# A change to a kernel

A Trainium2 kernel in raw Bass for eight cores. Each change is traced through the code before it is run; then its result is given, and at the end why.

## The inputs

From the reference program:

~~~python
kernel_name = 'mk_metaformer_d1_conv_nhwc384_1a5eb8'
_drawn_inputs = setup_inputs
def setup_inputs(seed: int = 0):
    np.random.seed(seed)
    _w = jnp.asarray
    def _rec_inputs():
        import jax
        import jax.numpy as jnp
        _gk = jax.random.key(seed)
        x = -0.0005963 + 1.001 * jax.random.normal(jax.random.fold_in(_gk, 1), (8, 32, 32, 384), jnp.float32)
        return x
    x = _rec_inputs()
    def _L0_conv_setup():
        import jax, jax.numpy as jnp
        import numpy as np
        B, H, W, DIM = (8, 32, 32, 384)
        HEAD_DIM = 32
        NUM_HEADS = DIM // HEAD_DIM
        ATTN_DIM = NUM_HEADS * HEAD_DIM
        GP_NUM = 20
        key = jax.random.key(seed)
        k1, k2, k3, k4 = jax.random.split(key, 4)
        x = jax.random.normal(k1, (B, H, W, DIM), dtype=jnp.float32)
        W_qkv = jax.random.normal(k2, (DIM, 3 * ATTN_DIM), dtype=jnp.float32) * DIM ** (-0.5)
        gp_w = jax.random.normal(k3, (GP_NUM, DIM), dtype=jnp.float32) * DIM ** (-0.5)
        t_param = jnp.ones((1,), dtype=jnp.float32)
        W_proj = jax.random.normal(k4, (ATTN_DIM, DIM), dtype=jnp.float32) * ATTN_DIM ** (-0.5)
        return {'x': x, 'W_qkv': W_qkv, 'gp_w': gp_w, 't_param': t_param, 'W_proj': W_proj}
    _L0_conv_all = _L0_conv_setup()
    _L0_conv_in = {k: v for k, v in _L0_conv_all.items() if k in ('W_qkv', 'gp_w', 't_param', 'W_proj', )}
    del _L0_conv_all
    def _L0_ffn_setup():
        import jax, jax.numpy as jnp
        import numpy as np
        D_MODEL = 384
        D_FF = 1536
        key = jax.random.key(seed)
        k_x, k1, k2, k3, k4 = jax.random.split(key, 5)
        std = 0.02
        return {'x': jax.random.normal(k_x, (16, 2048, D_MODEL), dtype=jnp.float32), 'c_fc_1': std * jax.random.normal(k1, (1536, 32), dtype=jnp.float32), 'c_fc_2': std * jax.random.normal(k2, (1, 12), dtype=jnp.float32), 'c_proj_1': std * jax.random.normal(k3, (32, 1536), dtype=jnp.float32), 'c_proj_2': std * jax.random.normal(k4, (12, 1), dtype=jnp.float32)}
    _L0_ffn_all = _L0_ffn_setup()
    _L0_ffn_in = {k: v for k, v in _L0_ffn_all.items() if k in ('c_fc_1', 'c_fc_2', 'c_proj_1', 'c_proj_2', )}
    del _L0_ffn_all
    return {
        "x": x,
        "L0_conv_W_qkv": _L0_conv_in["W_qkv"],
        "L0_conv_gp_w": _L0_conv_in["gp_w"],
        "L0_conv_t_param": _L0_conv_in["t_param"],
        "L0_conv_W_proj": _L0_conv_in["W_proj"],
        "L0_ffn_c_fc_1": _L0_ffn_in["c_fc_1"],
        "L0_ffn_c_fc_2": _L0_ffn_in["c_fc_2"],
        "L0_ffn_c_proj_1": _L0_ffn_in["c_proj_1"],
        "L0_ffn_c_proj_2": _L0_ffn_in["c_proj_2"],
    }
def setup_inputs(seed=0):
    import zlib
    import numpy as np
    out = dict(_drawn_inputs(seed))
    spreads = {}
    factors = {'L0_conv_gp_w': 8.0,
     'L0_ffn_c_fc_1': 8.0,
     'L0_ffn_c_fc_2': 8.0,
     'L0_ffn_c_proj_1': 8.0,
     'L0_ffn_c_proj_2': 8.0}
    for name, (base, spread) in spreads.items():
        noise = np.random.default_rng([zlib.crc32(name.encode()), seed]).standard_normal(out[name].shape)
        drawn = base * np.exp(spread * noise) if base else spread * noise
        out[name] = jnp.asarray(drawn.astype(out[name].dtype))
    for name, factor in factors.items():
        out[name] = (out[name] * factor).astype(out[name].dtype)
    return out
~~~

## The kernel

This version passes the check below. Parts that the changes do not touch are left out, as marked.

~~~python
from contextlib import ExitStack
import concourse.bass as bass
from concourse import mybir
F32 = mybir.dt.float32
F32R = mybir.dt.float32r
ALU = mybir.AluOpType
ACT = mybir.ActivationFunctionType
X = mybir.AxisListType.X
P = 128
CORES = 8
TOK, DIM = 1024, 384
HEAD_DIM, GP_NUM, FF = 32, 20, 1536
HEADS = DIM // HEAD_DIM
HG = P // HEAD_DIM
GROUPS = HEADS // HG
KC = DIM // P
TT = TOK // P
CH = 512
NC = TOK // CH
KRON = 32
KIN = DIM // KRON
FB = FF // P
NT = HG * TT
SCALE = float(HEAD_DIM) ** -0.5
SPLIT = 3 * HEAD_DIM
AUG = SPLIT + 2
TILES = HEADS * TT
LAG = 13
AV_LAG = 2
AV_RUN = 2
RING, COPIES, VALUES, G_SLOTS = 6, 3, 4, 2
AV_PARTS = P // HEAD_DIM
AV_W = TOK // AV_PARTS
PIECES = 4
PIECE = TOK // PIECES
S_BANK, ST_BANK, GG_BANK, AV_BANK, SIDE_BANK = 0, 2, 4, 6, 7
CHUNK = 2
CHUNKS = TT // CHUNK
CW = CHUNK * P
TILE_BANKS = (0, 2)
Z_BANK, H_BANKS, P_BANK = 4, (1, 5, 6, 7), 3
PAIRS, HIDDEN = FB // 2, 12
WIDE = DIM + KRON
BY_HAND = 2
DRAIN = TILES - LAG
FILL = LAG - 1
assert FILL % 3 == 0
LOGIT_BANKS = (SIDE_BANK, AV_BANK)
WARM = (12, 4, 6)
QK0 = (("q", 0), ("k", 0), ("k", 1), ("q", 1))
def qk0_count(what, half):
    return QK0.index((what, half)) + 1
def qk0_bank(what, half):
    return 6 * half + (what == "k")
def xt_bank(t):
    return t if t < 6 else t - 4
def over(first, steps, pieces=6):
    return tuple(first + i * steps // pieces for i in range(pieces))
def every_other(first, steps, pieces=6):
    return tuple(first + 2 * (i * steps // pieces) for i in range(pieces))
def scores_first(s):
    return LAG < s <= TILES and s % 2 == 0
SIDE = [
    ("v", 0, 0, over(0, 2)), ("g", 0, 0, (2,)), ("g", 0, 1, (4,)), ("v", 0, 1, over(2, 4)),
    ("q", 1, 0, over(5, 4)), ("lse", 0, 0, (9,)), ("q", 1, 1, over(9, 4)), ("logit", 1, 0, (14,)), ("logit", 1, 1, (16,)),
    ("lse", 1, 0, (17,)), ("k", 1, 0, every_other(18, 2)), ("k", 1, 1, every_other(22, 2)), ("lse", 2, 0, (25,)),
    ("v", 1, 0, every_other(26, 3)), ("g", 1, 0, (32,)), ("lse", 3, 0, (33,)), ("g", 1, 1, (34,)),
    ("v", 1, 1, every_other(36, 3)), ("lse", 4, 0, (41,)), ("q", 2, 0, every_other(42, 2)),
    ("q", 2, 1, every_other(46, 2)), ("lse", 5, 0, (49,)), ("k", 2, 0, every_other(50, 2)),
    ("k", 2, 1, every_other(54, 2)), ("lse", 6, 0, (57,)), ("logit", 2, 0, (58,)), ("logit", 2, 1, (60,)),
    ("v", 2, 0, every_other(62, 2)), ("lse", 7, 0, (65,)), ("g", 2, 0, (66,)), ("g", 2, 1, (68,)),
    ("v", 2, 1, every_other(70, 2)), ("lse", 8, 0, (73,)),
    ("proj", 0, 0, (74, 74)), ("proj", 0, 1, (76, 76)), ("proj", 0, 2, (78, 78)), ("proj", 0, 3, (80, 80)), ("lse", 9, 0, (81,)),
    ("proj", 1, 4, (82, 82, 84, 84)), ("proj", 1, 5, (86, 86, 88, 88)), ("lse", 10, 0, (89,)),
    ("proj", 1, 6, (90, 90, 92, 92)), ("proj", 1, 7, (94, 94, 96, 96)), ("lse", 11, 0, (97,)),
    ("proj", 2, 0, (100, 100)), ("proj", 2, 1, (104, 104)),
]
W_PART_STEPS, FC1_AT = 7, 9
X_PART_AT, X_PART_STEPS = 18, 7
GW_EXP, GW_SUM, GW_NORM = (1, 18, 62), (2, 19, 63), (3, 20, 64)
FILL_TURNS = 6
SPLIT_FROM = {("q", 2): 48, ("k", 2): 52}
TAKE_Z, TAKE_MLP = (4, 9, 15), (8, 14, 20)
FOLDED = TT - CHUNK
PROJECT_AT, BACK_AT = (3, 5, 8), (11, 17, 23)
TURN_AT = {5: (2, 3), 10: (4,), 11: (5,), 16: (6,), 17: (7,)}
OUT_AT = {9: (0, 1, 2), 15: (3, 4, 5), 21: (6, 7, 8)}
STEPS = TILES + LAG + AV_LAG + 2
def s_bank(s):
    return (S_BANK, GG_BANK, ST_BANK)[s % 3] if s < FILL else S_BANK
def s_at(step):
    return [s for s in range(TILES) if (max(s - 2, 0) if s <= FILL else s - 1) == step]
def st_bank(j):
    return ST_BANK if j <= DRAIN else (ST_BANK, GG_BANK, S_BANK)[(j - 1 - DRAIN) % 3]
def gg_bank(j):
    return GG_BANK if j <= DRAIN else (GG_BANK, S_BANK, ST_BANK)[(j - DRAIN) % 3]
def side_turn(what, g, part):
    return [item[:3] for item in SIDE].index((what, g, part))
def shares():
    return [(g, t) for what, g, t, _ in SIDE if what == "proj"]
def share_of(g):
    return ((0,), (0, 1), (1,))[g]
def side_bank(turn):
    return AV_BANK if turn < FILL_TURNS and turn % 2 else SIDE_BANK
def turns_before(turn):
    return sum(side_bank(n) == side_bank(turn) for n in range(turn))
def side_done(what, g, part):
    return SIDE[side_turn(what, g, part)][3][-1] + 1
def split_step(what, g, piece):
    if g == 0:
        return side_done(what, g, piece // 2)
    return max(side_done(what, g, piece // 2) + 1 + piece % 2, SPLIT_FROM.get((what, g), 0) + piece)
def splits_at(step):
    return [(what, g, piece) for what in "qkg" for g in range(GROUPS) for piece in range(PIECES)
            if (g > 0 or what == "g") and split_step(what, g, piece) == step]
def metaformer_layer(nc, x, w_qkv, w_proj, w_proj_last, gp_blocks, t_param, fc1, fc2, p1, p2_blocks, p2, out):
    x_t = x.rearrange("(t p) c -> t p c", p=P)
    out_t = out.rearrange("(t p) c -> t p c", p=P)
    with ExitStack() as ctx:
        def sb(name, shape, dt=F32):
            return ctx.enter_context(nc.sbuf_tensor(name, shape, dt))
        def sem(name):
            return ctx.enter_context(nc.semaphore(name))
        wqkv = sb("wqkv", [P, GROUPS, 3, KC, P])
        wproj = sb("wproj", [P, KC, WIDE])
        gpb = sb("gpb", [P, GROUPS, HG * GP_NUM])
        fc1_s = sb("fc1_s", [P, FF], F32R)
        w_last = sb("w_last", [P, WIDE])
        f2_s = sb("f2_s", [P, KIN])
        p1_s = sb("p1_s", [P, FB, KRON])
        p2_s, p2_row = sb("p2_s", [P, DIM]), sb("p2_row", [P, KIN])
        f2_sum, f2_mean = sb("f2_sum", [P, 1]), sb("f2_mean", [P, 1])
        w_sum, w_mean = sb("w_sum", [P, KC]), sb("w_mean", [P, KC])
        ident = sb("ident", [P, P])
        fold, fold_half = sb("fold", [P, KRON]), sb("fold_half", [P, 2, KRON])
        tpar = sb("tpar", [P, 8])
        minus_half, minus_one = sb("minus_half", [P, 1]), sb("minus_one", [P, 1])
        eps1, eps2 = sb("eps1", [P, 1]), sb("eps2", [P, 1])
        y = sb("y", [P, TT, WIDE])
        xn_t = sb("xn_t", [P, KC, TOK])
        attn_t = sb("attn_t", [P, GROUPS, TOK])
        x_stats_s = sb("x_stats_s", [P, TT, 8])
        x_var, x_rstd = sb("x_var", [P, TT]), sb("x_rstd", [P, TT])
        y_stats_s = sb("y_stats_s", [P, TT, 8])
        ones = sb("ones", [P, (AUG - SPLIT) * HG * TOK // P])
        y_var, y_rstd = sb("y_var", [P, TT]), sb("y_rstd", [P, TT])
        z_s = sb("z_s", [P, CHUNKS, CW], F32R)
        mean_part = sb("mean_part", [P, TT])
        q_src, kg_src = sb("q_src", [P, TOK]), sb("kg_src", [P, TOK])
        q_hi, q_lo = sb("q_hi", [P, TOK], F32R), sb("q_lo", [P, TOK], F32R)
        k_hi, k_lo = sb("k_hi", [P, TOK], F32R), sb("k_lo", [P, TOK], F32R)
        g_hi, g_lo = sb("g_hi", [P, TOK], F32R), sb("g_lo", [P, TOK], F32R)
        q_st = sb("q_st", [AUG, HG, TOK], F32R)
        k_st = sb("k_st", [AUG, HG, TOK], F32R)
        ga_st = sb("ga_st", [SPLIT, G_SLOTS, TOK], F32R)
        gb_st = sb("gb_st", [SPLIT, G_SLOTS, TOK], F32R)
        gw = sb("gw", [P, NT, HEAD_DIM])
        gmax, gsum, grec = sb("gmax", [P, NT]), sb("gsum", [P, NT]), sb("grec", [P, NT])
        v_s = sb("v_s", [P, 2, TOK])
        neg_s = sb("neg_s", [P, COPIES, TOK])
        neg_max, row_sum = sb("neg_max", [P, TILES]), sb("row_sum", [P, TILES])
        log_sum, neg_lse = sb("log_sum", [P, TILES]), sb("neg_lse", [P, TILES])
        lse_hi, lse_lo = sb("lse_hi", [TT, P], F32R), sb("lse_lo", [TT, P], F32R)
        attn = sb("attn", [P, RING, TOK])
        csum, crec = sb("csum", [P, TILES]), sb("crec", [P, TILES])
        vc = sb("vc", [P, VALUES, HEAD_DIM])
        o_s = sb("o_s", [P, 2, AV_W])
        attn_flat = attn[:, :, :].rearrange("p r n -> p (r n)")
        xn = attn_flat[:, 0:TT * DIM].rearrange("p (t c) -> p t c", c=DIM)
        fc1_raw = attn_flat[:, TT * DIM:TT * DIM + FF]
        hidden_s = attn_flat[:, 0:HIDDEN * CH].rearrange("p (f n) -> p f n", n=CH)
        w_work = attn_flat[:, 0:3 * TOK]
        w_blocks = w_work[:, 0:KC * DIM].rearrange("p (k j i) -> p k j i", k=KC, i=KIN)
        w_rows = w_work[:, 0:KC * DIM].rearrange("p (a i) -> p a i", i=KIN)
        w_halves = w_work[:, KC * DIM:KC * DIM + 6 * KC * KRON].rearrange("p (a i) -> p a i", i=6)
        w_thirds = w_work[:, KC * DIM + 6 * KC * KRON:KC * DIM + 9 * KC * KRON].rearrange("p (a i) -> p a i", i=3)
        w_pair = w_work[:, KC * DIM + 9 * KC * KRON:KC * DIM + 10 * KC * KRON]
        z4 = g_hi[:, :].rearrange("p (t r j) -> p t r j", r=P // KRON, j=KRON)
        x_work = wqkv[:, 0, :, :, :].rearrange("p w k n -> p (w k n)")
        x_blocks = x_work[:, 0:DIM].rearrange("p (j i) -> p j i", i=KIN)
        x_halves = x_work[:, DIM:DIM + 6 * KRON].rearrange("p (j i) -> p j i", i=6)
        x_thirds = x_work[:, DIM + 6 * KRON:DIM + 9 * KRON].rearrange("p (j i) -> p j i", i=3)
        x_pair = x_work[:, DIM + 9 * KRON:DIM + 10 * KRON]
        part_s = q_src[:, 0:2 * WIDE].rearrange("p (i c) -> p i c", c=WIDE)
        mlp_part = o_s
        spread = kg_src[:, 0:2 * DIM].rearrange("p (i j k) -> p i j k", i=2, k=KIN)
        ps = ctx.enter_context(nc.psum_tensor("ps", [P, 8, CH], F32))
        def wide(bank):
            return ps[:, bank:bank + NC, :].rearrange("p a n -> p (a n)")
        x_loaded = [sem(f"x_loaded{i}") for i in range(TT)]
        qk0_in, qkv_in, v_in, fc1_in = sem("qk0_in"), sem("qkv_in"), sem("v_in"), sem("fc1_in")
        gp_in, weights_in, t_in = sem("gp_in"), sem("weights_in"), sem("t_in")
        last_attn = [sem(f"last_attn{c}") for c in range(AV_PARTS)]
        last_in, centred_ok, x_part_ok, x_part_step = (
            sem("last_in"), sem("centred_ok"), sem("x_part_ok"), sem("x_part_step"))
        first_in, wproj_in, w_part_step, wide_ok = sem("first_in"), sem("wproj_in"), sem("w_part_step"), sem("wide_ok")
        ident_ok, const_ok, ones_ok = sem("ident_ok"), sem("const_ok"), sem("ones_ok")
        t_neg, t_exp, t_act, t_dve, fc1_ok = sem("t_neg"), sem("t_exp"), sem("t_act"), sem("t_dve"), sem("fc1_ok")
        x_stat, x_var_ok, x_rstd_ok, xn_ok, xt_mm, xt_ok = (
            sem("x_stat"), sem("x_var_ok"), sem("x_rstd_ok"), sem("xn_ok"), sem("xt_mm"), sem("xt_ok"))
        qk0_mm, qk0_hi, qk0_lo, q0_whole = sem("qk0_mm"), sem("qk0_hi"), sem("qk0_lo"), sem("q0_whole")
        logit0_mm, logit0_ok = sem("logit0_mm"), sem("logit0_ok")
        side_mm, side_free, alt_free = sem("side_mm"), sem("side_free"), sem("alt_free")
        split_hi, q_split, k_split, g_split = sem("split_hi"), sem("q_split"), sem("k_split"), sem("g_split")
        stacked = [sem(f"stacked{h}") for h in range(HG)]
        g_stacked = [sem(f"g_stacked{h}") for h in range(G_SLOTS)]
        g_exp, g_rec, g_ok = sem("g_exp"), sem("g_rec"), sem("g_ok")
        s_mm, s_max, s_exp, s_log, lse_ok, lse_hi_ok = (
            sem("s_mm"), sem("s_max"), sem("s_exp"), sem("s_log"), sem("lse_ok"), sem("lse_hi_ok"))
        lse_in = [sem(f"lse_in{h}") for h in range(HG)]
        st_mm, st_exp, gg_mm, a_ok = sem("st_mm"), sem("st_exp"), sem("gg_mm"), sem("a_ok")
        c_ok, vc_ok, av_mm, av_ev = sem("c_ok"), sem("vc_ok"), sem("av_mm"), sem("av_ev")
        attn_in = [sem("attn_in0"), sem("attn_in1")]
        part_ok = sem("part_ok")
        pj_mm, y_ok, y_stat, y_var_ok, y_rstd_ok = (
            sem("pj_mm"), sem("y_ok"), sem("y_stat"), sem("y_var_ok"), sem("y_rstd_ok"))
        z_hi_ok, z4_ok, z_mm, z_ok = sem("z_hi_ok"), sem("z4_ok"), sem("z_mm"), sem("z_ok")
        h_mm, h_ok, p_mm, p_ev, e_mm = sem("h_mm"), sem("h_ok"), sem("p_mm"), sem("p_ev"), sem("e_mm")
        out_ok, spread_ok, fold_ok, last_vc_ok = sem("out_ok"), sem("spread_ok"), sem("fold_ok"), sem("last_vc_ok")
        stored = sem("stored")
        dve_step, pool_step = sem("dve_step"), sem("pool_step")
        def wait_turn(engine, what, g, part):
            engine.wait_ge(side_mm, side_turn(what, g, part) + 1)
        def wait_taken(engine, what, g, part):
            turn = side_turn(what, g, part)
            engine.wait_ge(freed(turn), turns_before(turn) + 1)
        def freed(turn):
            return side_free if side_bank(turn) == SIDE_BANK else alt_free
        def stacked_by(hd):
            g, h = divmod(hd, HG)
            return 6 * 16 * (g + 1) - (3 * 16 if h == 0 else 0)
        def turns_at(s):
            return [item[:3] for item in SIDE if item[3][-1] + 1 == s]
        block = ctx.enter_context(nc.Block())
        @block.sync
        def _(sp):
            for t in range(0, TT, 2):
                sp.dma_start(y[:, t, 0:DIM], x_t[t]).then_inc(x_loaded[t], 16)
            sp.wait_ge(const_ok, 2)
            sp.dma_start(k_st[SPLIT:AUG, :, :].bitcast(F32), ones[:, :]).then_inc(ones_ok, 16)
            for t in (TT - 2, TT - 1):
                sp.wait_ge(x_loaded[t], 16)
            sp.dma_start(wqkv[:, 0, 2, :, :], w_qkv[:, 0, 2, :, :]).then_inc(v_in, 16)
            sp.dma_start(fc1_raw, fc1).then_inc(fc1_in, 16)
            sp.dma_start(f2_s[:, :], fc2).then_inc(wproj_in, 16)
            sp.dma_start(wproj[:, :, 0:DIM], w_proj).then_inc(wproj_in, 16)
            sp.dma_start(wqkv[:, 1, :, :, :], w_qkv[:, 1, :, :, :]).then_inc(qkv_in, 16)
            def stack(parts, dst, rows, slot, signal, places=range(3)):
                for r in places:
                    sp.dma_start(dst[HEAD_DIM * r:HEAD_DIM * (r + 1), slot, :].bitcast(F32),
                                 parts[r][rows, :].bitcast(F32)).then_inc(signal, 16)
            def rows_of(hd):
                return slice(HEAD_DIM * (hd % HG), HEAD_DIM * (hd % HG + 1))
            def stack_q(hd, places=range(3)):
                stack((q_hi, q_hi, q_lo), q_st, rows_of(hd), hd % HG, stacked[hd % HG], places)
            def stack_k(hd, places=range(3)):
                stack((k_hi, k_lo, k_hi), k_st, rows_of(hd), hd % HG, stacked[hd % HG], places)
            def restack_q(hd):
                sp.wait_ge(q_split, hd // HG)
                sp.wait_ge(st_mm, TT * (hd - HG + 1))
                stack_q(hd)
            def restack_k(hd):
                sp.wait_ge(k_split, hd // HG)
                stack_k(hd)
            def stack_g(hd):
                sp.wait_ge(g_split, hd // HG + 1)
                if hd >= G_SLOTS:
                    sp.wait_ge(gg_mm, TT * (hd - G_SLOTS + 1))
                stack((g_hi, g_hi, g_lo), ga_st, rows_of(hd), hd % G_SLOTS, g_stacked[hd % G_SLOTS])
                stack((g_hi, g_lo, g_hi), gb_st, rows_of(hd), hd % G_SLOTS, g_stacked[hd % G_SLOTS])
            def load_lse(hd):
                for r, part in enumerate((lse_hi, lse_lo)):
                    if r == 0:
                        sp.wait_ge(lse_hi_ok, hd + 1)
                    else:
                        wait_taken(sp, "lse", hd, 0)
                    sp.dma_start(q_st[SPLIT + r:SPLIT + r + 1, hd % HG, :].bitcast(F32).rearrange("o (t n) -> o t n", n=P),
                                 part[:, :].bitcast(F32)).then_inc(lse_in[hd % HG], 16)
            def load_attn(hd):
                sp.wait_ge(av_ev, hd + 1)
                for c in range(BY_HAND * P // AV_W if hd == HEADS - 1 else 0, AV_PARTS):
                    sp.dma_start(attn_t[rows_of(hd), hd // HG, c * AV_W:(c + 1) * AV_W],
                                 o_s[HEAD_DIM * c:HEAD_DIM * (c + 1), hd % 2, :]).then_inc(last_attn[c] if hd == HEADS - 1 else attn_in[hd % 2], 16)
            def load_last(_):
                sp.wait_ge(wide_ok, 1)
                for c in range(AV_PARTS):
                    sp.dma_start(w_last[HEAD_DIM * c:HEAD_DIM * (c + 1), DIM:WIDE],
                                 wproj[P - HEAD_DIM:P, KC - 1, DIM:WIDE]).then_inc(last_in, 16)
            def stack_first_q(half, signal):
                cols = slice(half * CH, (half + 1) * CH)
                sp.wait_ge(qk0_hi, qk0_count("q", half))
                for r, part in enumerate((q_hi, q_hi, q_lo)):
                    if part is q_lo:
                        sp.wait_ge(qk0_lo, qk0_count("q", half))
                    sp.dma_start(q_st[HEAD_DIM * r:HEAD_DIM * (r + 1), 0, cols].bitcast(F32),
                                 part[rows_of(0), cols].bitcast(F32)).then_inc(signal, 16)
            def stack_both(hd):
                stack_q(hd)
                stack_k(hd)
# ... lines 300 to 312 left out
            for hd in range(HEADS):
# ... lines 314 to 318 left out
                jobs.append((max(split_step("g", g, PIECES - 1) + (1.5 if g > 0 else 1.1),
                                  TT * (hd - G_SLOTS) + TT + LAG + 0.5), stack_g, hd))
                jobs.append((SIDE[side_turn("lse", hd, 0)][3][0] + 1.2, load_lse, hd))
                jobs.append((TT * hd + TT + LAG + AV_LAG + 0.7, load_attn, hd))
            jobs.append((LAG + 0.4, load_last, 0))
# ... lines 324 to 326 left out
            def store(a, b):
                sp.dma_start(out_t[a:b].rearrange("t p c -> p t c"), y[:, a:b, 0:DIM]).then_inc(stored, 16)
# ... lines 329 to 361 left out
            def rest_of_fc1(r):
                rows_r = slice(KRON * r, KRON * (r + 1))
                pool.tensor_tensor(fc1_s[rows_r, :], attn_flat[rows_r, TT * DIM:TT * DIM + FF],
                                   fc1_s[rows_r, :].bitcast(F32), ALU.subtract).then_inc(fc1_ok, 1)
            splits = [0]
            def split(whole, hi, lo, piece, done):
                cols = slice(piece * PIECE, (piece + 1) * PIECE)
                pool.tensor_copy(hi[:, cols], whole[:, cols]).then_inc(split_hi, 1)
                splits[0] += 1
                pool.wait_ge(split_hi, splits[0])
                last = pool.tensor_tensor(lo[:, cols], whole[:, cols], hi[:, cols].bitcast(F32), ALU.subtract)
                if piece == PIECES - 1:
                    last.then_inc(done, 1)
# ... lines 375 to 416 left out
            def weigh_g(g, these):
                n = these.stop - these.start
                pool.tensor_tensor(gw[:, these, 0:GP_NUM], gw[:, these, 0:GP_NUM],
                                   grec[:, these].unsqueeze(2).broadcast_to([P, n, GP_NUM]), ALU.mult).then_inc(g_ok, 1)
# ... lines 421 to 501 left out
        def _(act):
# ... lines 503 to 510 left out
            def take_x(t):
                act.wait_ge(xt_mm, t + 1)
                act.copy(xn_t[:, :, t * P:(t + 1) * P],
                         ps[:, xt_bank(t), 0:DIM].rearrange("p (k n) -> p k n", k=KC)).then_inc(xt_ok, 1)
            def take_qk0(what, part):
                half = slice(part * CH, (part + 1) * CH)
                act.wait_ge(qk0_mm, qk0_count(what, part))
                if what == "q":
                    act.mul(q_hi[:, half], ps[:, qk0_bank("q", part), :], SCALE).then_inc(qk0_hi, 1)
                else:
                    act.copy(k_hi[:, half], ps[:, qk0_bank("k", part), :]).then_inc(qk0_hi, 1)
            def take_q0_whole(half):
                act.wait_ge(qk0_lo, qk0_count("q", half))
                act.mul(q_src[:, half * CH:(half + 1) * CH], ps[:, qk0_bank("q", half), :], SCALE).then_inc(q0_whole, 1)
# ... lines 525 to 538 left out
            def exp_g(these):
                act.activation(gw[:, these, 0:GP_NUM], gw[:, these, 0:GP_NUM], ACT.Exp, scale=tpar[:, 6:7]).then_inc(g_exp, 1)
# ... lines 541 to 545 left out
            def side(what, g, part):
                half = slice(part * CH, (part + 1) * CH)
                if what in ("logit", "lse") or (what, g, part) == ("g", 0, 1):
                    return
                wait_turn(act, what, g, part)
# ... lines 551 to 568 left out
                elif what == "proj":
                    n = shares().index((g, part))
                    if n == 0:
                        act.wait_ge(q_split, GROUPS - 1)
                        wait_taken(act, "logit", GROUPS - 1, 1)
                    if n >= 2:
                        act.wait_ge(part_ok, n - 1)
                    act.copy(part_s[:, n % 2, :], side_ps[:, 0:WIDE]).then_inc(done, 1)
            def log_sums(hd):
                cols = slice(TT * hd, TT * (hd + 1))
                act.wait_ge(s_exp, TT * (hd + 1))
                act.activation(log_sum[:, cols], row_sum[:, cols], ACT.Ln).then_inc(s_log, 1)
            def exp_products(j):
                act.wait_ge(st_mm, j + 1)
                if j == 0:
                    act.wait_ge(wide_ok, 1)
                    act.wait_ge(xt_mm, TT)
                if j == 3:
                    act.wait_ge(fc1_ok, 3)
                if j >= RING:
                    act.wait_ge(av_mm, j - RING + 1)
                act.activation(attn[:, j % RING, :], wide(st_bank(j)), ACT.Exp).then_inc(st_exp, 1)
            for s in range(STEPS):
# ... lines 592 to 610 left out
                if s in GW_EXP:
# ... lines 612 to 614 left out
                    else:
                        for part in range(NC):
                            wait_taken(act, "logit", g, part)
                    exp_g(slice(NT // 2 if g == 0 else 0, NT))
            act.preload_act_table(ACT.Gelu)
            def take_z(c):
                act.wait_ge(z_mm, CHUNK * (c + 1))
                act.copy(z_s[:, c, :], ps[:, Z_BANK, 0:CW]).then_inc(z_ok, 1)
            def gelu(q):
                act.wait_ge(h_mm, q + 1)
                if q >= HIDDEN:
                    act.wait_ge(p_mm, (q - HIDDEN) // 2 + 1)
                act.activation(hidden_s[:, q % HIDDEN, :], ps[:, H_BANKS[q % len(H_BANKS)], :], ACT.Gelu).then_inc(h_ok, 1)
            def take_mlp(c):
                act.wait_ge(p_mm, (c + 1) * KC)
                if c == 1:
                    for part in range(BY_HAND * P // AV_W, AV_PARTS):
                        act.wait_ge(last_attn[part], 16)
                if c >= 2:
                    act.wait_ge(e_mm, CHUNK * (c - 1))
                act.copy(mlp_part[:, c % 2, :], ps[:, P_BANK, 0:CW]).then_inc(p_ev, 1)
# ... lines 636 to 644 left out
        def _(pe):
            pe.wait_ge(ident_ok, 1)
            def transpose_x(t):
                pe.wait_ge(xn_ok, t + 1)
                if xt_bank(t) != t:
                    pe.wait_ge(xt_ok, xt_bank(t) + 1)
                for k in range(KC):
                    mm = pe.transpose(ps[:, xt_bank(t), k * P:(k + 1) * P], xn[:, t, k * P:(k + 1) * P], ident[:, :])
                mm.then_inc(xt_mm, 1)
            def qk0(what, first):
                if what == "q" and first == 0:
                    pe.wait_ge(qk0_in, 16)
                pe.wait_ge(xt_ok, first + 2)
                tok, at = slice(first * P, (first + 2) * P), first * P % CH
                for k in range(KC):
                    mm = pe.matmul(ps[:, qk0_bank(what, first * P // CH), at:at + 2 * P], wqkv[:, 0, "qk".index(what), k, :],
                                   xn_t[:, k, tok], start=(k == 0), stop=(k == KC - 1))
                if at + 2 * P == CH:
                    mm.then_inc(qk0_mm, 1)
            def keep_awake(n):
                for _ in range(n):
                    pe.matmul(ps[:, TT - 1, 0:P], ident[:, :], ident[:, :], start=True, stop=True)
# ... lines 667 to 680 left out
            def logits(g, part, bank):
                w = HG * GP_NUM
                for i in range(4):
                    t = 4 * part + i
                    mm = pe.matmul(ps[:, bank, i * w:(i + 1) * w], q_src[:, t * P:(t + 1) * P], gpb[:, g, :],
                                   start=True, stop=True)
                return mm
# ... lines 688 to 693 left out
            def side(turn, what, g, part, piece, pieces):
# ... lines 695 to 709 left out
                elif what == "v":
                    if turn == side_turn("v", 0, 0) and piece == 0:
                        pe.wait_ge(v_in, 16)
                    for n in range(4 * KC * piece // pieces, 4 * KC * (piece + 1) // pieces):
                        i, k = divmod(n, KC)
                        t = 4 * part + i
                        mm = pe.matmul(side_ps[:, i * P:(i + 1) * P], xn_t[:, k, t * P:(t + 1) * P],
                                       wqkv[:, g, 2, k, :],
                                       start=(k == 0), stop=(k == KC - 1))
                elif what == "logit":
                    if part == 0:
                        wait_taken(pe, "q", g, 1)
# ... lines 722 to 794 left out
            def project_early(t):
                rows = slice(0, P - HEAD_DIM)
                if t == 0:
                    for n in range(2):
                        pe.wait_ge(attn_in[n], 16 * AV_PARTS * (HEADS // 2 - n))
                    pe.wait_ge(st_exp, TILES)
                else:
                    pe.wait_ge(a_ok, TILES - 1)
                pe.matmul(ps[:, TILE_BANKS[t], 0:WIDE], attn_t[rows, KC - 1, t * P:(t + 1) * P], wproj[rows, KC - 1, :],
                          start=True, stop=False)
# ... lines 805 to 842 left out
            def project(t):
                if t >= len(TILE_BANKS):
                    pe.wait_ge(y_ok, t - len(TILE_BANKS) + 1)
                here, tok = ps[:, TILE_BANKS[t % len(TILE_BANKS)], 0:WIDE], slice(t * P, (t + 1) * P)
                alone = (1, t) in shares()
                if not alone:
                    pe.matmul(here, attn_t[:, 1, tok], wproj[:, 1, :], start=True, stop=False)
                pe.wait_ge(last_attn[t * P // AV_W], 16)
                pe.matmul(here, attn_t[:, KC - 1, tok], wproj[:, KC - 1, :], start=alone, stop=True).then_inc(pj_mm, 1)
            def project_last(t):
                if t == 0:
                    pe.wait_ge(av_ev, HEADS)
                    pe.wait_ge(last_in, 16 * AV_PARTS)
                c, i = divmod(t * P, AV_W)
                rows = slice(HEAD_DIM * c, HEAD_DIM * (c + 1))
                pe.matmul(ps[:, TILE_BANKS[t % len(TILE_BANKS)], 0:WIDE], o_s[rows, (HEADS - 1) % 2, i:i + P], w_last[rows, :],
                          start=False, stop=True).then_inc(pj_mm, 1)
            def turn(t):
                pe.wait_ge(z4_ok, t + 1)
                c, i = divmod(t, CHUNK)
                if i == 0 and c > 0:
                    pe.wait_ge(z_ok, c)
                pe.transpose(ps[:, Z_BANK, i * P:(i + 1) * P], z4[:, t, :, :].rearrange("p r j -> p (r j)").bitcast(F32),
                             ident[:, :]).then_inc(z_mm, 1)
            def hidden_pair(q):
                c, n = divmod(q, PAIRS)
                if n == 0:
                    pe.wait_ge(z_ok, c + 1)
                if q >= len(H_BANKS):
                    pe.wait_ge(h_ok, q - len(H_BANKS) + 1)
                for i in range(2):
                    f = 2 * n + i
                    mm = pe.matmul(ps[:, H_BANKS[q % len(H_BANKS)], i * CW:(i + 1) * CW], fc1_s[:, f * P:(f + 1) * P],
                                   z_s[:, c, :], start=True, stop=True)
                mm.then_inc(h_mm, 1)
            def mlp_out(r):
                c, n = divmod(r, KC)
                pe.wait_ge(h_ok, 2 * r + 2)
                if n == 0 and c > 0:
                    pe.wait_ge(p_ev, c)
                for i in range(4):
                    pair, half = 2 * r + i // 2, i % 2
                    mm = pe.matmul(ps[KRON * i:KRON * (i + 1), P_BANK, 0:CW], p1_s[:, 4 * n + i, :],
                                   hidden_s[:, pair % HIDDEN, half * CW:(half + 1) * CW], start=(n == 0), stop=(n == KC - 1))
                mm.then_inc(p_mm, 1)
# ... lines 888 to 901 left out
            def stay_awake(n):
                for _ in range(n):
                    pe.matmul(ps[:, H_BANKS[1], :], fc1_s[:, 0:P], fc1_s[:, 0:CH], start=True, stop=True)
# ... lines 905 to 929 left out
        def _(dve):
            steps = [0]
            def mark(ins):
                steps[0] += 1
                ins.then_inc(dve_step, 1)
            def settle():
                dve.wait_ge(dve_step, steps[0])
            def step(ins):
                mark(ins)
                settle()
            def norm_x(t):
                dve.wait_ge(x_rstd_ok, t + 1)
                dve.tensor_scalar(xn[:, t, :], y[:, t, 0:DIM], x_stats_s[:, t, 6:7], x_rstd[:, t:t + 1],
                                  ALU.subtract, ALU.mult).then_inc(xn_ok, 1)
# ... lines 944 to 956 left out
            def rest_of_qk0(n):
                what, part = QK0[n]
                half, side_ps = slice(part * CH, (part + 1) * CH), ps[:, qk0_bank(what, part), :]
                dve.wait_ge(qk0_hi, n + 1)
                if what == "q":
                    dve.scalar_tensor_tensor(q_lo[:, half], side_ps, SCALE, q_hi[:, half].bitcast(F32),
                                             ALU.mult, ALU.subtract).then_inc(qk0_lo, 1)
                else:
                    dve.tensor_tensor(k_lo[:, half], side_ps, k_hi[:, half].bitcast(F32),
                                      ALU.subtract).then_inc(qk0_lo, 1)
            def sum_g(these):
                step(dve.tensor_reduce(gsum[:, these], gw[:, these, 0:GP_NUM], X, ALU.add))
                dve.reciprocal(grec[:, these], gsum[:, these]).then_inc(g_rec, 1)
            def take_logits(part, bank, taken):
                w = NT // 2
                these = slice(w * part, w * (part + 1))
                logits = ps[:, bank, 0:w * GP_NUM].rearrange("p (a m) -> p a m", m=GP_NUM)
                step(dve.tensor_reduce(gmax[:, these], logits, X, ALU.max))
                dve.tensor_tensor(gw[:, these, 0:GP_NUM], logits,
                                  gmax[:, these].unsqueeze(2).broadcast_to([P, w, GP_NUM]),
                                  ALU.subtract).then_inc(taken, 1)
            def take_logits0(part):
                dve.wait_ge(logit0_mm, part + 1)
                take_logits(part, LOGIT_BANKS[part], logit0_ok)
# ... lines 981 to 998 left out
            def side(what, g, part):
                turn = side_turn(what, g, part)
                side_ps, done = ps[:, side_bank(turn), :], freed(turn)
                if what == "logit":
                    wait_turn(dve, what, g, part)
                    take_logits(part, side_bank(turn), done)
                elif (what, g, part) == ("g", 0, 1):
                    wait_turn(dve, what, g, part)
                    dve.tensor_copy(kg_src[:, part * CH:(part + 1) * CH], side_ps).then_inc(done, 1)
                elif what == "lse":
                    wait_turn(dve, what, g, part)
                    if g > 0:
# ... lines 1011 to 1047 left out
            def z_hi(t):
                dve.wait_ge(y_rstd_ok, t + 1)
                dve.tensor_scalar(z4[:, t, 0:2, :], y[:, t, DIM:WIDE].unsqueeze(1).broadcast_to([P, 2, KRON]),
                                  y_rstd[:, t:t + 1], None, ALU.mult).then_inc(z_hi_ok, 1)
            def z_lo(t):
                dve.wait_ge(z_hi_ok, t + 1)
                dve.scalar_tensor_tensor(z4[:, t, 2:4, :], y[:, t, DIM:WIDE].unsqueeze(1).broadcast_to([P, 2, KRON]),
                                         y_rstd[:, t:t + 1], z4[:, t, 0:2, :].bitcast(F32),
                                         ALU.mult, ALU.subtract).then_inc(z4_ok, 1)
# ... lines 1057 to 1089 left out
def kernel(x, L0_conv_W_qkv, L0_conv_gp_w, L0_conv_t_param, L0_conv_W_proj,
# ... lines 1091 to 1094 left out
    def rows(w):
        w = np.asarray(w)
        return np.ascontiguousarray(w.reshape(-1, P, w.shape[1]).transpose(1, 0, 2))
# ... lines 1098 to 1104 left out
    arrays = {
# ... lines 1106 to 1108 left out
        "w_proj_last": np.ascontiguousarray(np.tile(np.asarray(L0_conv_W_proj)[DIM - HEAD_DIM:], (AV_PARTS, 1))),
        "gp_blocks": blocks.reshape(P, GROUPS, HG * GP_NUM),
        "t_param": np.ascontiguousarray(np.broadcast_to(np.asarray(L0_conv_t_param).reshape(1, 1), (P, 1))),
        "fc1": np.ascontiguousarray(np.tile(np.asarray(L0_ffn_c_fc_1).T, (4, 1))),
# ... lines 1113 to 1120 left out
    args = [nc.dram_tensor(name, a.shape, mybir.dt.from_np(a.dtype), kind="ExternalInput").ap()
            for name, a in in_maps[0].items()]
    args.append(nc.dram_tensor("out", (TOK, DIM), F32, kind="ExternalOutput").ap())
# ... lines 1124 to 1127 left out
~~~

## The check

Each version is built for the chip and then run in the instruction-level simulator with its race detector on. The run must end, and the outputs must be finite and agree with the reference within bounds. A version can fail by a data race, a semaphore race, a deadlock, NaN or inf, wrong values, a read of memory that it has not written, or a refusal by the build. The simulator fills memory that was never written with NaN and refuses most reads of bytes that still belong to an earlier tile.

## Change 1, to the kernel above

~~~diff
--- before.py
+++ after.py
@@ -61,8 +61,8 @@
 def scores_first(s):
     return LAG < s <= TILES and s % 2 == 0
 SIDE = [
-    ("v", 0, 0, over(0, 2)), ("g", 0, 0, (2,)), ("g", 0, 1, (4,)), ("v", 0, 1, over(2, 4)),
-    ("q", 1, 0, over(5, 4)), ("lse", 0, 0, (9,)), ("q", 1, 1, over(9, 4)), ("logit", 1, 0, (14,)), ("logit", 1, 1, (16,)),
+    ("v", 0, 0, over(0, 2)), ("g", 0, 0, (2,)), ("v", 0, 1, over(3, 3)), ("g", 0, 1, (4,)),
+    ("q", 1, 0, over(7, 2)), ("lse", 0, 0, (9,)), ("q", 1, 1, over(10, 3)), ("logit", 1, 0, (14,)), ("logit", 1, 1, (16,)),
     ("lse", 1, 0, (17,)), ("k", 1, 0, every_other(18, 2)), ("k", 1, 1, every_other(22, 2)), ("lse", 2, 0, (25,)),
     ("v", 1, 0, every_other(26, 3)), ("g", 1, 0, (32,)), ("lse", 3, 0, (33,)), ("g", 1, 1, (34,)),
     ("v", 1, 1, every_other(36, 3)), ("lse", 4, 0, (41,)), ("q", 2, 0, every_other(42, 2)),
~~~

### Trace

1. The hunk edits only `SIDE`.
 - `("v", 0, 1, ...)` moves from position 3 to position 2, and its steps go from `over(2, 4)` to `over(3, 3)`.
 - `("g", 0, 1, (4,))` moves from position 2 to position 3.
 - `("q", 1, 0)` goes from `over(5, 4)` to `over(7, 2)`.
 - `("q", 1, 1)` goes from `over(9, 4)` to `over(10, 3)`.
 - Touched: turn numbers, PSUM banks 6 and 7, `side_mm`, `side_free`, `alt_free`. No shape or tile changes.

2. Step lists, from `first + i * steps // pieces` with six pieces.
 - `over(0, 2)` is 0,0,0,1,1,1.
 - `over(3, 3)` is 3,3,4,4,5,5.
 - `over(7, 2)` is 7,7,7,8,8,8.
 - `over(10, 3)` is 10,10,11,11,12,12.
 - The old v list `over(2, 4)` was 2,2,3,4,4,5.

3. Banks, from `AV_BANK if turn < FILL_TURNS and turn % 2 else SIDE_BANK`.
 - Turn 0 is v(0,0) in bank 7, and turn 1 is g(0,0) in bank 6.
 - Turn 2 is now v(0,1) in bank 7, and turn 3 is g(0,1) in bank 6.
 - Turn 4 is q(1,0) in bank 7, turn 5 is lse 0 in bank 6, and turn 6 is q(1,1) in bank 7.
 - Before, v(0,1) had bank 6 and g(0,1) had bank 7. Both chunks overlap in time, but in different banks, so they do not overwrite one another.

4. Do the freeing counts still match? `freed(turn)` follows the bank. v(0,1) has `turns_before(2)` = 1 and needs v(0,0) taken. g(0,1) has `turns_before(3)` = 1 and needs g(0,0) taken. q(1,0) has 2 and starts at step 7, after v(0,1) is due for taking at step 6. `wait_taken` for lse 0 and g(0,1) computes the same way. DVE's g branch uses `done = freed(turn)`, now `alt_free`, which agrees with bank 6. These counts close by `turns_before`.

5. Do later deadlines move? `side_done("q", 1, 0)` was 8+1 = 9 and is 9; `side_done("q", 1, 1)` was 13 and is 13. `side_done("g", 0, 1)` stays 5, and v(0,1) stays 6. So `split_step` and the `jobs` keys derived from it are unchanged.

6. Does the single counter `side_mm` still rise in turn order? The consumer waits `engine.wait_ge(side_mm, side_turn(what, g, part) + 1)`. That gives v(0,0) 1, g(0,0) 2, v(0,1) 3, g(0,1) 4. PE's `side` takes `piece, pieces`; its closing increment is left out, but the waits count one per finished turn, at the last piece.

7. PE order by step: v(0,0) finishes at step 1, so `side_mm` = 1. g(0,0) finishes at step 2, giving 2. v(0,1) pieces 0 and 1 run at step 3. Pieces 2 and 3 and the whole of g(0,1) run at step 4, so g(0,1) lifts the counter to 3. Pieces 4 and 5 of v(0,1) run at step 5 and lift it to 4. Completion therefore runs opposite to turn numbers 2 and 3. In the old table g(0,1) was turn 2 and finished at step 4, v(0,1) was turn 3 and finished at step 5: consistent.

8. What does v(0,1)'s reader do? ACT's `side` returns early only for logit, lse and g(0,1), so for v(0,1) it runs `wait_turn(act, ...)`, a wait for 3, at step 6 by `turns_at`. That value comes from g(0,1)'s matmuls, while a third of v(0,1), about four of its twelve matmuls (n = 8 to 11, tokens i = 2 at k = 2 and all of i = 3), is not yet issued. The read of bank 7 then has no edge to them.

9. Could another ACT wait cover it? Scores run ahead: by `s_at`, PE issues tile 6 at step 4 and tile 7 at step 5. An increment on tile 6's scores proves by itself only PE up to step 4. ACT's loop order is left out, but no printed wait reaches the end of step 5. The Trainium skill's PSUM page says two engines on one bank and quadrant at once is a collision, so the overlap is a fault even without stale words.

10. The g(0,1) reader on DVE waits for 4, which is late by one turn but safe: it fires after v(0,1) at PE step 5. PE step 5 scores tile 7 in the bank of tile 4, consumed earlier, so no cycle appears from the printed lines. All `side_mm` increments come from PE, which the tensor engine page says completes matmuls in program order, so the counter value itself is not ambiguous.

11. Weighing: freeing and bank use hold; the inverted completion order does not. ACT's copy of v(0,1) from bank 7 is expected to be reported as unordered against PE's last v(0,1) matmuls. Wrong values would only be a consequence of the same early read, so the forecast is a data race in PSUM.

Verdict before the run: it fails with a data race (chance of passing: 4 in 100).

### Result

The version failed with a data race.

~~~text
PsumBankConflict: PSUM bank conflict (core 0): Activation READ(ps) and the earlier PE WRITE(ps) both use PSUM bank 7, partitions 0-31, and nothing orders them: the earlier instruction is PE instruction #126 and engine Activation is only synchronized with PE instructions through #120.
Prior Instruction I-2179 :  PE Matmult out=[dt.float32@ps_set+3968:[[4096, 128], [1, 128]]] in=[dt.float32@wqkv_set+1024:[[3456, 128], [1, 128]], dt.float32@xn_t_set+2944:[[3072, 128], [1, 128]]] start_tensor_calc=False stop_tensor_calc=True tile_size=(128, 128) tile_position=(0, 0)  update:S[side_mm]++1
Current Instruction I-1334 : ACT TensorCopy wait:S[side_mm]>=3 out=[dt.float32@v_s_set+512:[[2048, 128], [1, 512]]] in=[dt.float32@ps_set+3584:[[4096, 128], [1, 512]]]  update:S[side_free]++1
~~~

## Trying a fix

Steps 7 and 8 found this fault. Activation's `side_mm` >= 3 takes the count of g(0,1), which reaches it only to PE #120; v(0,1)'s closing matmul is PE #126 (I-2179), writing bank 7 unordered against Activation's read, I-1334.

~~~diff
--- before.py
+++ after.py
@@ -62,5 +62,5 @@
     return LAG < s <= TILES and s % 2 == 0
 SIDE = [
-    ("v", 0, 0, over(0, 2)), ("g", 0, 0, (2,)), ("v", 0, 1, over(3, 3)), ("g", 0, 1, (4,)),
+    ("v", 0, 0, over(0, 2)), ("g", 0, 0, (2,)), ("v", 0, 1, over(3, 2)), ("g", 0, 1, (4,)),
     ("q", 1, 0, over(7, 2)), ("lse", 0, 0, (9,)), ("q", 1, 1, over(10, 3)), ("logit", 1, 0, (14,)), ("logit", 1, 1, (16,)),
     ("lse", 1, 0, (17,)), ("k", 1, 0, every_other(18, 2)), ("k", 1, 1, every_other(22, 2)), ("lse", 2, 0, (25,)),
~~~

`over(3, 2)` is 3,3,3,4,4,4, so v(0,1) ends at step 4 ahead of g(0,1), giving counts 3 and 4. This needs turn order within a step; the passing table needed it at step 2, where v(0,1) waited for g(0,0) to be taken. v(0,1) is now taken at step 5, before q(1,0) starts at step 7, and the other table entries keep their steps. Left-out per-step code is the main risk, judged small. Chance of passing: 86 in 100.

The patched version passed the check.

The run confirms the cure: v(0,1) now finishes before g(0,1), so each wait on `side_mm` matches its turn. The patched version was not run on a chip. It keeps the new turn order, the bank swap and both q lists, and gives up v(0,1)'s spread over a third step. The turn order within step 4, and the wait at step 2 from which the forecast inferred it, rest on left-out lines; the forecast says this only of per-step code in general.

## Why change 1 failed

The rule comes from `wait_turn`: it waits for `side_turn(what, g, part) + 1`, a number taken from the order of `SIDE`, while a counter only records how many turns have finished. The table before the change was safe because its turns finished in list order, g(0,1) at step 4 and v(0,1) at step 5.

On a chip (not run), ACT could copy unfinished sums, and by the Trainium skill's PSUM page two engines on one bank and quadrant at once is a collision with wrong reads.

The trace in hindsight. The forecast before the first run was right. Step 7 decided it by setting finishing steps against turn numbers, and step 8 followed that to ACT's wait for 3; both hold.

Step 6 rested on PE's left-out closing increment; the message settles it with `update:S[side_mm]++1` on v(0,1)'s last matmul. Step 9 rested on ACT's left-out loop; the message settles that no other wait covered the read. Step 10's claims that all `side_mm` increments come from PE and that tile 4's bank was consumed earlier rest on left-out lines, which the failing run does not settle.

The pass of the patched version supports steps 3 and 4: the swapped banks and their freeing counts hold once the finishing order is right.

To carry over. When a schedule table's order also numbers the waits on a shared counter, and its entries are reordered or stretched, check that each entry's last step does not fall after the last step of an entry listed behind it, and that entries which end in the same step finish there in listed order.
